# A change to a kernel

A Trainium2 kernel in raw Bass. Each change is traced through the code before it is run; then its result is given, and at the end why.

## The inputs

The reference program's inputs, by name, type and shape:

~~~text
x: float32 [2, 1024, 256]
ctx_1024: float32 [2, 77, 256]
L0_xattn_W_attn: float32 [256, 768]
L0_xattn_b_attn: float32 [768]
L0_xattn_W_proj: float32 [256, 256]
L0_xattn_b_proj: float32 [256]
L0_ffn_W_fc: float32 [1024, 256]
L0_ffn_ln_w: float32 [1024]
L0_ffn_ln_b: float32 [1024]
L0_ffn_W_proj: float32 [256, 1024]
~~~

## The kernel

This version passes the check below. Parts that the changes do not touch are left out, as marked.

~~~python
from contextlib import ExitStack
import concourse.bass as bass
from concourse import mybir
F32 = mybir.dt.float32
BF16 = mybir.dt.bfloat16
F16 = mybir.dt.float16
ALU = mybir.AluOpType
ACT = mybir.ActivationFunctionType
AX = mybir.AxisListType
B, T, D = 2, 1024, 256
MEM = 77
NH, HD = 16, 16
H = 1024
P = 128
KD = D // P
HG = 4
GB = NH // HG
NG = B * GB
S = MEM + T
KB = -(-S // P)
LAST = S - (KB - 1) * P
SP = 1104
CH = 512
NC = B * T // CH
CB = T // CH
TT = CH // P
HJ = H // P
LN_EPS = 1e-5
TERN_EPS = 1e-6
BIG = -1e30
LOWEST = -3.0e38
PAIRS = [(0, 0), (0, 1), (0, 2), (1, 0), (1, 1), (2, 0)]
KR = len(PAIRS) * HD
KM = KR + 3
BLOCKS = [[0, 3, 1, 2, 4], [0, 7, 1, 6, 2, 5, 3, 4, 8]]
STEPS = []
# ... lines 37 to 41 left out
NS = len(STEPS)
CEND = [max(s for s, st in enumerate(STEPS) if st[0] == c) for c in range(CB)]
DIAG = []
# ... lines 45 to 47 left out
NDIAG = sum(d is not None for d in DIAG)
UNITS = []
# ... lines 50 to 58 left out
NU = len(UNITS)
assert NU == NS
UA = sum(u[0] < TT for u in UNITS)
MSLOTS = max(u[1] for u in UNITS) + 1
LOADS = len(PAIRS)
MXB = 3
ROWS_AT = (0, UA + 1)
ITEMS = HG * NU + 2
PROJECT_AT = NS - 6
DEVIATIONS_AT = max(s for s in range(NS - 3) if DIAG[s])
BIAS_AT = next(s for s in range(CEND[0] + 1, NS) if DIAG[s])
FOLD_AT = HG * NU // 2 - 2 * HJ
def item(nu, h):
    return HG * nu + h + sum(nu > at for at in ROWS_AT)
def rows_item(which):
    return HG * (ROWS_AT[which] + 1) + which
PRIME, DMA_PRIME = 1, 16
PB = 4
LAG = 2
def build(nc, x, ctx_in, w_attn, b_attn, w_proj, b_proj, w_fc, ln_w, ln_b, w_out, out):
    q_scr = nc.dram_tensor("q_scr", [NG, HG, HD, 3, T], BF16).ap()
    k_scr = nc.dram_tensor("k_scr", [NG, HG, HD, 3, SP], BF16).ap()
    v_scr = nc.dram_tensor("v_scr", [NG, KB * P, 2 * HG * HD], F32).ap()
    y_scr = nc.dram_tensor("y_scr", [B, GB, P, T], F32).ap()
    r_scr = nc.dram_tensor("r_scr", [B, NH, T], F32).ap()
    m_scr = nc.dram_tensor("m_scr", [3, HG * TT, P], BF16).ap()
# ... lines 85 to 89 left out
    with ExitStack() as es:
        def sb(name, shape, dt=F32):
            return es.enter_context(nc.sbuf_tensor(name, shape, dt))
        def sem(name):
            return es.enter_context(nc.semaphore(name))
        def sems(name, n):
            return [sem(f"{name}{i}") for i in range(n)]
        ps = es.enter_context(nc.psum_tensor("ps", [P, 8, CH], F32))
# ... lines 98 to 118 left out
        stk_e = [sb(f"stk_e{i}", [P, HG, SP], BF16) for i in range(2)]
        vst = [sb(f"vst{i}", [P, KB, HG, 2 * HD]) for i in range(2)]
        probs = [sb(f"probs{i}", [P, HG, CH]) for i in range(PB)]
        window = sb("window", [P, S], BF16)
# ... lines 123 to 149 left out
        resid = [sb(f"resid{i}", [P, CH]) for i in range(2)] + [probs[3][:, i, :] for i in range(2)]
        vtile = sb("vtile", [P, TT, NH, 2 * HD])
        vctx = sb("vctx", [MEM, B, NH, 2 * HD])
        ctx_t = sb("ctx_t", [MEM, B, D])
        ctx_p = sb("ctx_p", [P, 3, B * KD, MEM], BF16)
        ctx_r = sb("ctx_r", [P, B * KD * MEM])
        den = [sb(f"den{i}", [P, NH * T // P]) for i in range(B)]
        rden = [sb(f"rden{i}", [P, NH * T // P]) for i in range(B)]
        def room(t, first, shape, dt=F32):
            v = t[:, :, :].rearrange("p a b -> p (a b)").bitcast(F32)
            a, b = shape
            words = a * b // (1 if dt == F32 else 2)
            v = v[:, first:first + words]
            return (v if dt == F32 else v.bitcast(dt)).rearrange("p (a b) -> p a b", b=b)
# ... lines 164 to 184 left out
        fc_ld, wo_ld, small_ld, qkvw_ld = sem("fc_ld"), sem("wo_ld"), sem("small_ld"), sem("qkvw_ld")
        late_ld, ctx_ld = sem("late_ld"), sem("ctx_ld")
        dve_w, dve_a, dve_b, pool_own = sem("dve_w"), sem("dve_a"), sem("dve_b"), sem("pool_own")
        const_ready, ones_ready = sem("const_ready"), sem("ones_ready")
        abs_ready, gam_full = sem("abs_ready"), sem("gam_full")
        tern_ready, wt_full, wt_read = sem("tern_ready"), sem("wt_full"), sem("wt_read")
        w2_ready, cc_full, cc_read = sem("w2_ready"), sem("cc_full"), sem("cc_read")
        ctx_full, ctx_p1, ctx_p2, ctx_p3 = sem("ctx_full"), sem("ctx_p1"), sem("ctx_p2"), sem("ctx_p3")
        ctx_st, vctx_ready = sem("ctx_st"), sem("vctx_ready")
        x_ld = sem("x_ld")
        ve_ready, rs_ready, xn_ready = sem("ve_ready"), sem("rs_ready"), sem("xn_ready")
# ... lines 196 to 216 left out
        XT = ps[:, 0:2, :]
        QK = [ps[:, 2, :], ps[:, 3, :], ps[:, 6, :], ps[:, 7, :]]
        VV = [ps[:, 4, 0:D], ps[:, 5, 0:D]]
        CT = ps[:, 6, 0:B * KD * MEM]
        WT = [ps[:, 2, :].bitcast(F16), ps[:, 3, :].bitcast(F16)]
        GAM = ps[:, 0, 0:2]
        CC = [ps[:, 0, 0:D], ps[:, 1, 0:D]]
        SC = [ps[:, 0:2, :], ps[:, 2:4, :]]
        MX = [ps[:, b, :] for b in (4, 5, 7)]
        ACC = ps[:, 6, :]
        MT = [mx[0:3 * HG * TT, 0:P // 2].bitcast(BF16) for mx in MX]
        LN = ps[:, 2:4, :]
        LN0 = ps[:, 4:6, :]
        FC = [ps[:, 4, :], ps[:, 5, :]]
        FO = ps[:, 6:8, :]
        block = es.enter_context(nc.Block())
        def not_first(n):
            return not isinstance(n, int) or n > 0
        def prime(eng, value, *signals):
            for signal in signals:
                eng.sem_inc(signal, value)
        def wait_apart(eng, *waits):
            waits = [(signal, count if isinstance(count, int) else eng.to_reg(count)) for signal, count in waits]
            eng.wait_ge(const_ready, 6)
            for signal, count in waits:
                eng.wait_ge(signal, count)
        def items_before(g, local):
            if isinstance(g, int) and g == -1 and local <= rows_item(0):
                return local
            if isinstance(g, int) and g == NG - 1:
                local -= HG * (ROWS_AT[0] + 1)
            return ITEMS * (g + 1) + local - 1
        def bank_free(g, local):
            earlier = local - MXB
            if earlier >= 0 and not (isinstance(g, int) and g == NG - 1):
                return items_before(g, earlier) + 1
            if isinstance(g, int) and g == -1:
                return 0
            return items_before(g - 1, max(k for k in range(ITEMS) if k % MXB == local % MXB)) + 1
        def wait_all(eng, *waits):
            waits = [(sig, count if isinstance(count, int) else eng.to_reg(count)) for sig, count in waits]
            for signal, count in waits:
                eng.wait_ge(signal, count)
        def occ(i, off):
            return i + off // 2
        @block.sync
        def _(sp):
            prime(sp, PRIME, *sc_full)
            def load_x(n):
                if not_first(n):
                    sp.wait_ge(xn_ready, TT * n)
                sp.dma_start(x_a[:, :, :], x_ch[n]).then_inc(x_ld, 16)
            for b in range(B):
                sp.dma_start(ctx_t[:, b, :], ctx_in[b]).then_inc(ctx_ld, 16)
            load_x(0)
            sp.dma_start(wqkv[:, :, :], w_attn.rearrange("(k p) n -> p k n", p=P)).then_inc(qkvw_ld, 16)
            sp.dma_start(bqk[:, :], b_attn[0:2 * D].rearrange("(m p) -> p m", p=P),
                         allow_slow_non_contiguous=True).then_inc(qkvw_ld, 16)
            sp.dma_start(bv[:, :], b_attn[2 * D:3 * D].partition_broadcast(P)).then_inc(qkvw_ld, 16)
            sp.dma_start(raw_fc, w_fc.rearrange("(p j) d -> p j d", j=HJ)).then_inc(fc_ld, 16)
            sp.dma_start(raw_out, w_out.rearrange("(k p) h -> p k h", p=P)).then_inc(wo_ld, 16)
            load_x(1)
            sp.dma_start(lnw[:, :], ln_w.rearrange("(p j) -> p j", j=HJ)).then_inc(small_ld, 16)
            sp.dma_start(lnb[:, :], ln_b.rearrange("(p j) -> p j", j=HJ)).then_inc(small_ld, 16)
            sp.dma_start(wpr[:, :, :], w_proj.rearrange("(k p) n -> p k n", p=P)).then_inc(late_ld, 16)
            sp.dma_start(bpr[:, :], b_proj.partition_broadcast(P)).then_inc(late_ld, 16)
            sp.wait_ge(vctx_ready, 2)
            for b in range(B):
                sp.dma_start(v_st_view[b, 0:MEM], vctx[:, b, :, :].rearrange("p (g h) d -> p g (h d)", g=GB))\
                    .then_inc(ctx_st, 16)
            for a, part_ready in enumerate((ctx_p1, ctx_p2, ctx_p3)):
                sp.wait_ge(part_ready, 1)
                sp.dma_start(k_st[:, :, a, 0:MEM].rearrange("m r t -> r m t"), ctx_p[:, a, :, :]).then_inc(ctx_st, 16)
            q_tiles = q_st.rearrange("(b k) r a (c t) -> b c k r a t", k=KD, c=CB)
            k_tiles = k_st[:, :, :, MEM:S].rearrange("(b k) r a (c t) -> b c k r a t", k=KD, c=CB)
            v_tiles = v_st_view[:, MEM:S].rearrange("b (c i p) g d -> b c i p g d", i=TT, p=P)
            def store_chunk(n, more):
                for m in range(2 * KD):
                    sp.wait_ge(p3_ready, 2 * KD * n + m + 1)
                    dst = (q_tiles if m < KD else k_tiles)[n // CB, n % CB, m % KD]
                    sp.dma_start(dst, parts[m][:, :, :]).then_inc(qk_st[m], 16)
                    if m == 1 and more:
                        load_x(n + 2)
                for tt in range(TT):
                    sp.wait_ge(v_ready, TT * n + tt + 1)
                    sp.dma_start(v_tiles[n // CB, n % CB, tt],
                                 vtile[:, tt, :, :].rearrange("p (g h) d -> p g (h d)", g=GB)).then_inc(v_st[tt], 16)
            def stored(chunks):
                for done in qk_st + v_st:
                    sp.wait_ge(done, 16 * chunks)
            def load_stack(q_dst, k_dst, g, done):
                for r, (qa, ka) in enumerate(PAIRS):
                    rows = slice(r * HD, (r + 1) * HD)
                    sp.dma_start(q_dst[rows, :, :], q_scr[g, :, :, qa, :].rearrange("h d t -> d h t")).then_inc(done, 16)
                    sp.dma_start(k_dst[rows, :, 0:S], k_scr[g, :, :, ka, 0:S].rearrange("h d t -> d h t"))\
                        .then_inc(done, 16)
            def load_values(v_dst, g, done):
                sp.dma_start(v_dst[:, 0:KB - 1, :, :].rearrange("p j h d -> p j (h d)"),
                             v_scr[g, 0:(KB - 1) * P, :].rearrange("(j p) d -> p j d", p=P)).then_inc(done, 16)
                sp.dma_start(v_dst[0:LAST, KB - 1, :, :].rearrange("p h d -> p (h d)"),
                             v_scr[g, (KB - 1) * P:S, :]).then_inc(done, 16)
            def copy_stack(par, loads, *before):
                wait_all(sp, *before, (m_ld[par], 16 * 2 * LOADS * loads))
                sp.dma_start(stq_e[par][0:KR, :, :], stq_m[par][0:KR, :, :]).then_inc(e_ld[par], 16)
                sp.dma_start(stk_e[par][0:KR, :, 0:S], stk_m[par][0:KR, :, 0:S]).then_inc(e_ld[par], 16)
            def place_max_rows(par, c, q, g):
                sp.wait_ge(mx_read, items_before(g, rows_item(1 - c)) + 1)
                sp.dma_start(m_scr.rearrange("a r t -> (a r) t"), mrows[:, :]).then_inc(mr_st, 16)
                sp.wait_ge(mr_st, 16 * q + 16)
                sp.dma_start(stq_e[par][KR:KM, :, c * CH:(c + 1) * CH],
                             m_scr.rearrange("a (h i) t -> a h (i t)", h=HG)).then_inc(mr_ld, 16)
            with sp.Fori(0, NC - 2) as n:
                store_chunk(n, True)
            assert CB == 2 and NC == B * CB
# ... lines 331 to 333 left out
            load_stack(stq_m[0], stk_m[0], 0, m_ld[0])
            with sp.Fori(NC - 2, NC) as n:
                store_chunk(n, False)
            sp.wait_ge(tern_ready, 2)
# ... lines 338 to 341 left out
            place_max_rows(0, 0, 0, -1)
            heads = y_scr.rearrange("b g (h r) t -> b (g h) r t", r=2 * HD)
            values_of = heads[:, :, 0:HD, :].rearrange("b (k h) r (c t) -> b c k h r t", k=KD, c=CB)
            wide_of = r_scr.rearrange("b (k h o) (c t) -> b c k h o t", k=KD, o=1, c=CB)
            def invert(b):
                sp.dma_start(den[b][:, :], heads[b, :, HD, :].rearrange("h (x t) -> h x t", t=P)).then_inc(den_ld, 16)
                sp.wait_ge(rden_ready, b + 1)
                sp.dma_start(r_scr[b].rearrange("h (x t) -> (h x) t", t=P), rden[b][:, :]).then_inc(rden_st, 16)
                sp.wait_ge(rden_st, 16 * b + 16)
            def load_chunk(n):
                if not_first(n):
                    sp.wait_ge(ynT_ready, n)
                for k in range(KD):
                    sp.dma_start(yraw[:, k, :], values_of[n // CB, n % CB, k]).then_inc(c_ld, 16)
                    sp.dma_start(rwide[:, k, :], wide_of[n // CB, n % CB, k].to_broadcast([NH // KD, HD, CH]))\
                        .then_inc(c_ld, 16)
                if not_first(n):
                    sp.wait_ge(xb_ready, n)
                sp.dma_start(x_a[:, :, :], x_ch[n]).then_inc(x3_ld, 16)
            def slot(i, u, more_m, more_e):
# ... lines 362 to 374 left out
                    wait_all(sp, (mx_full, items_before(g, 0)), (e_ld[u], 16 * 2 * (i + 1)))
                    load_stack(stq_m[u], stk_m[u], g + 2, m_ld[u])
                if more_e:
                    sp.wait_ge(pv_done, PB + NS * g)
                    load_values(vst[1 - u], g + 1, vs_ld[1 - u])
                sp.wait_ge(y_ready[0], PRIME + g + 1)
                sp.dma_start(y_scr[g // GB, g % GB, :, 0:CH], ystage[0][:, :]).then_inc(y_st[0], 16)
                if more_e:
                    place_max_rows(1 - u, 0, 2 * g + 2, g)
                else:
                    load_chunk(1)
                sp.wait_ge(y_ready[1], PRIME + g + 1)
                sp.dma_start(y_scr[g // GB, g % GB, :, CH:T], ystage[1][:, :]).then_inc(y_st[1], 16)
            with sp.Fori(0, NG // 2 - 1) as i:
                slot(i, 0, True, True)
                slot(i, 1, True, True)
            slot(NG // 2 - 1, 0, False, True)
            slot(NG // 2 - 1, 1, False, False)
            for c in range(CB):
                sp.wait_ge(y_st[c], DMA_PRIME + 16 * NG)
            invert(1)
            def store(n):
                for pair in range(TT // 2):
                    tiles = slice(2 * pair, 2 * pair + 2)
                    sp.wait_ge(o_ready, TT * n + 2 * pair + 2)
                    sp.dma_start(out_ch[n][:, tiles, :], o_t[:, tiles, :]).then_inc(o_st, 16)
            with sp.Fori(2, NC) as n:
                load_chunk(n)
                store(n - 2)
            store(NC - 2)
            store(NC - 1)
            sp.wait_ge(o_st, DMA_PRIME + 32 * NC)
        @block.gpsimd
        def _(pool):
            for t in (ident, identh, identt):
                pool.memset(t[:, :], 0.0).then_inc(pool_own, 1)
            pool.memset(window[:, :], 0.0).then_inc(pool_own, 1)
            pool.wait_ge(pool_own, 4)
            for t in (ident, identh, identt):
                pool.affine_select(out=t[:, :], in_=t[:, :], compare_op=ALU.not_equal, fill=1.0, base=0,
                                   pattern=[[-1, P]], channel_multiplier=1).then_inc(const_ready, 1)
            pool.affine_select(out=window[:, S - P:S], in_=window[:, S - P:S], compare_op=ALU.is_ge, fill=BIG,
                               base=0, pattern=[[-1, P]], channel_multiplier=1).then_inc(const_ready, 1)
            pool.memset(ones[:, :], 1.0).then_inc(const_ready, 1)
            pool.memset(nhalf[:, :], -0.5).then_inc(pool_own, 1)
            pool.memset(mean_w[:, :], 1.0 / (H * D)).then_inc(const_ready, 1)
            pool.memset(vtile[:, :, :, HD:2 * HD].rearrange("p i h d -> p (i h) d"), 1.0).then_inc(ones_ready, 1)
            pool.memset(vctx[:, :, :, HD:2 * HD], 1.0).then_inc(vctx_ready, 1)
            for c in range(CB):
                pool.memset(mpart[c][:, :, :, :], LOWEST).then_inc(ones_ready, 1)
            pool.memset(w2[:, :, D:D + 2], 1.0 / H).then_inc(ones_ready, 1)
            pool.wait_ge(pool_own, 5)
            pool.wait_ge(ctx_p2, 1)
            pool.tensor_tensor(ctx_p[:, 2, :, :].rearrange("p m t -> p (m t)"), ctx_r[:, :],
                               ctx_p[:, 1, :, :].rearrange("p m t -> p (m t)"), ALU.subtract).then_inc(ctx_p3, 1)
            def token_deviations(n):
                pool.wait_ge(ve_ready, n + 1)
                pool.tensor_tensor(rs[:, :], ve[:, :], nhalf[:, :], ALU.pow).then_inc(rs_ready, 1)
            def third_parts(n):
                for m in range(2 * KD):
                    pool.wait_ge(p2_ready, 2 * KD * n + m + 1)
                    pool.tensor_tensor(parts[m][:, 2, :], resid[m][:, :], parts[m][:, 1, :],
                                       ALU.subtract).then_inc(p3_ready, 1)
            token_deviations(0)
            with pool.Fori(0, NC - 1) as n:
                token_deviations(n + 1)
                third_parts(n)
            third_parts(NC - 1)
            pool.wait_ge(small_ld, 32)
            pool.wait_ge(wt_read, 2 * KD)
            pool.tensor_tensor(w2[:, :, 0:D], wT, lnw[:, :].rearrange("p (j o) -> p j o", o=1).to_broadcast([P, HJ, D]),
                               ALU.mult).then_inc(w2_ready, 1)
            pool.tensor_copy(lnb_wide, lnb[:, :].rearrange("p (j o) -> p j o", o=1).to_broadcast([P, HJ, P]))\
                .then_inc(w2_ready, 1)
            def with_bias(n):
                pool.wait_ge(x3_ld, 16 * n + 16)
                if not_first(n):
                    pool.wait_ge(x2_ready, 2 * n)
                pool.tensor_tensor(xb[:, :, :], x_a[:, :, :],
                                   bpr[:, :].rearrange("p (o d) -> p o d", o=1).to_broadcast([P, TT, D]),
                                   ALU.add).then_inc(xb_ready, 1)
            def deviations(n):
                pool.wait_ge(ve3, n + 1)
                pool.tensor_tensor(rs[:, :], ve[:, :], nhalf[:, :], ALU.pow).then_inc(rs3, 1)
            def slot(i, u, last=False):
                g = 2 * i + u
                for s, (c, j, col, tok, w) in enumerate(STEPS):
                    if DIAG[s] is None:
                        continue
                    a, dw = DIAG[s]
                    rows = P if j < KB - 1 else LAST
                    for k in range(2):
                        wait_apart(pool, (pr_ready[k], PRIME + NS * g + s + 1))
                        part = probs[(NS * u + s) % PB][0:rows, 2 * k:2 * k + 2, a:a + dw]
                        pool.affine_select(out=part, in_=part, compare_op=ALU.is_ge, fill=0.0,
                                           base=tok + a + MEM - P * j, pattern=[[0, 2], [1, dw]],
                                           channel_multiplier=-1).then_inc(sel_ready[k], 1)
                    if last and s == BIAS_AT:
                        pool.wait_ge(late_ld, 32)
                        with_bias(0)
                    if last and s == DEVIATIONS_AT:
                        deviations(0)
            with pool.Fori(0, NG // 2 - 1) as i:
                slot(i, 0)
                slot(i, 1)
            slot(NG // 2 - 1, 0)
            slot(NG // 2 - 1, 1, last=True)
            pool.wait_ge(cc_read, 2)
            def hidden_deviations(n, pair):
                pool.wait_ge(ve4, 2 * n + pair + 1)
                pool.tensor_tensor(rs_h[pair][:, :], ve_h[pair][:, :], nhalf[:, 0:2], ALU.pow).then_inc(rs4, 1)
            def squares(n):
                for j in range(HG):
                    pool.wait_ge(gel_ready, HJ * n + j + 1)
                    pool.tensor_tensor(sq[0][:, j, :], gel[j], gel[j], ALU.mult).then_inc(sq_ready[0], 1)
            def add_squares(n):
                pool.wait_ge(ssq_ready, 2 * n + 2)
                if not_first(n):
                    pool.wait_ge(fo_full, 2 * n)
                pool.tensor_tensor(ssq[:, :], halves[0][:, :], halves[1][:, :], ALU.add).then_inc(ssq_sum, 1)
            def with_c2(n):
                if not_first(n):
                    pool.wait_ge(o_ready, TT * n)
                pool.tensor_tensor(x2c[:, :, :], x2[:, :, :],
                                   c2[:, :].rearrange("p (o d) -> p o d", o=1).to_broadcast([P, TT, D]),
                                   ALU.add).then_inc(x2c_ready, 1)
            squares(0)
            with_c2(0)
            with pool.Fori(1, NC) as n:
                with_bias(n)
                add_squares(n - 1)
# ... lines 506 to 514 left out
        def _(act):
            prime(act, PB, pv_done)
            prime(act, DMA_PRIME, *y_st)
            act.wait_ge(ctx_full, 1)
            act.activation(ctx_p[:, 0, :, :].rearrange("p m t -> p (m t)"), CT, ACT.Copy).then_inc(ctx_p1, 1)
            def turned_chunk(n):
                act.wait_ge(xT_full, n + 1)
                if not_first(n):
                    act.wait_ge(v_full, TT * n)
                for k in range(KD):
                    act.activation(xnT[:, k, :], XT[:, k, :], ACT.Copy).then_inc(xT_evac, 1)
            def first_parts(n):
                for m in range(2 * KD):
                    act.wait_ge(qk_full, 2 * KD * n + m + 1)
                    if not_first(n):
                        act.wait_ge(qk_st[m], 16 * n)
                    act.activation(parts[m][:, 0, :], QK[m], ACT.Identity, bias=bqk[:, m:m + 1]).then_inc(p1_ready, 1)
            def turned_weights(which):
                for k in range(KD):
                    act.wait_ge(wt_full, KD * which + k + 1)
                    src = WT[k % 2].rearrange("p (j c) -> p j c", c=P)
                    dst = fcT[:, k, :, :] if which == 0 else wT[:, :, k * P:(k + 1) * P]
                    act.activation(dst, src, ACT.Copy).then_inc(wt_read, 1)
            def absolute_sums(which):
                act.wait_ge((fc_ld, wo_ld)[which], 16)
                act.activation(tern_b[:, which * HJ * D:(which + 1) * HJ * D],
                               (raw_fc, raw_out)[which].rearrange("p a b -> p (a b)"), ACT.Abs,
                               accum_out=gam[:, which:which + 1]).then_inc(abs_ready, 1)
# ... lines 543 to 547 left out
            turned_chunk(1)
            with act.Fori(1, NC - 1) as n:
                first_parts(n)
                turned_chunk(n + 1)
# ... lines 552 to 556 left out
                act.activation(stk_e[par][KR:KM, :, :].rearrange("r h s -> r (h s)"),
                               ones[KR:KM, 0:1].to_broadcast([KM - KR, HG * SP]), ACT.Copy).then_inc(ones_ready, 1)
            for which, dst in enumerate((c1, c2)):
                act.wait_ge(cc_full, which + 1)
                act.activation(dst[:, :], CC[which], ACT.Copy, scale=(-1.0, 1.0)[which]).then_inc(cc_read, 1)
            def high_parts(n, bank):
                act.wait_ge(ln_full, n + 1)
                for k in range(KD):
                    act.activation(hi[:, k, :], bank[:, k, :], ACT.Copy).then_inc(hi_ready, 1)
            def slot(i, u, last=False):
                g = 2 * i + u
                def save(c):
                    act.wait_ge(pv_done, PB + NS * g + CEND[c] + 1)
                    act.wait_ge(y_st[c], DMA_PRIME + 16 * g)
                    act.activation(ystage[c][:, :], ACC, ACT.Copy).then_inc(y_ready[c], 1)
                for s, (c, j, col, tok, w) in enumerate(STEPS):
                    rows = P if j < KB - 1 else LAST
                    if last and s == NS - 1:
                        high_parts(0, LN0)
                    for k in range(2):
                        act.wait_ge(sc_full[k], PRIME + NS * g + s + 1)
                        act.wait_ge(pv_done, NS * g + s + 1)
                        act.activation(probs[(NS * u + s) % PB][0:rows, 2 * k:2 * k + 2, 0:w], SC[k][0:rows, :, 0:w],
                                       ACT.Exp, scale=HD ** -0.5).then_inc(pr_ready[k], 1)
                    if s == CEND[0] + LAG:
                        save(0)
                save(1)
            with act.Fori(0, NG // 2 - 1) as i:
                slot(i, 0)
                slot(i, 1)
            slot(NG // 2 - 1, 0)
            slot(NG // 2 - 1, 1, last=True)
            def hidden(n):
                for j in range(HJ + 1):
                    if j < HJ:
                        act.wait_ge(fc_full, HJ * n + j + 1)
                        act.activation(gel[j], FC[j % 2], ACT.Gelu).then_inc(gel_ready, 1)
                    if j > HG:
                        act.wait_ge(gel_ready, HJ * n + j)
                        act.activation(sq[1][:, j - 1 - HG, :], gel[j - 1], ACT.Square).then_inc(sq_ready[1], 1)
            hidden(0)
            with act.Fori(1, NC) as n:
                high_parts(n, LN)
                hidden(n)
        @block.vector
        def _(dve):
            prime(dve, DMA_PRIME, o_st)
            own = [0]
            def chain(ins, signal=dve_w):
                own[0] += 1
                ins.then_inc(signal, 1)
                dve.wait_ge(signal, own[0])
            dve.wait_ge(ctx_ld, 16 * B)
            dve.tensor_copy(vctx[:, :, :, 0:HD], ctx_t[:, :, :].rearrange("p b (h d) -> p b h d", d=HD))\
                .then_inc(vctx_ready, 1)
            dve.wait_ge(ctx_p1, 1)
            flat = [ctx_p[:, a, :, :].rearrange("p m t -> p (m t)") for a in range(3)]
            chain(dve.tensor_tensor(ctx_r[:, :], CT, flat[0], ALU.subtract))
            dve.tensor_copy(flat[1], ctx_r[:, :]).then_inc(ctx_p2, 1)
            def token_statistics(n):
                dve.wait_ge(x_ld, 16 * n + 16)
                for tt in range(TT):
                    dve.bn_stats(stats[:, tt, :], x_a[:, tt, :]).then_inc(dve_a, 1)
                wait_apart(dve, (dve_a, 2 * TT * n + TT))
                for tt in range(TT):
                    dve.bn_aggr(mv[:, tt, :], stats[:, tt, :]).then_inc(dve_a, 1)
                dve.wait_ge(dve_a, 2 * TT * n + 2 * TT)
                dve.tensor_scalar(ve[:, :], mv[:, :, 1], LN_EPS, None, ALU.add).then_inc(ve_ready, 1)
            def normalise_tokens(n):
                dve.wait_ge(rs_ready, n + 1)
                if not_first(n):
                    dve.wait_ge(xT_full, n)
                for tt in range(TT):
                    dve.tensor_scalar(xn[:, tt, :], x_a[:, tt, :], mv[:, tt, 0:1], rs[:, tt:tt + 1],
                                      ALU.subtract, ALU.mult).then_inc(xn_ready, 1)
            def second_parts(n, tiles):
                for m in tiles:
                    dve.wait_ge(p1_ready, 2 * KD * n + m + 1)
                    if not_first(n):
                        dve.wait_ge(p3_ready, 2 * KD * (n - 1) + m + 1)
                    dve.scalar_tensor_tensor(resid[m][:, :], QK[m], bqk[:, m:m + 1], parts[m][:, 0, :],
                                             ALU.add, ALU.subtract).then_inc(r_ready, 1)
                    dve.wait_ge(r_ready, 2 * KD * n + m + 1)
                    dve.tensor_copy(parts[m][:, 1, :], resid[m][:, :]).then_inc(p2_ready, 1)
            def value_tiles(n, tiles):
                for tt in tiles:
                    dve.wait_ge(v_full, TT * n + tt + 1)
                    if not_first(n):
                        dve.wait_ge(v_st[tt], 16 * n)
                    dve.tensor_tensor(vtile[:, tt, :, 0:HD], VV[tt % 2].rearrange("p (h d) -> p h d", d=HD),
                                      bv[:, :].rearrange("p (h d) -> p h d", d=HD), ALU.add).then_inc(v_ready, 1)
            raw = (raw_fc, raw_out)
            def thresholds():
                dve.wait_ge(gam_full, 1)
                chain(dve.tensor_scalar(gam[:, 2:4], GAM, TERN_EPS, 0.5, ALU.add, ALU.mult))
                chain(dve.tensor_scalar(gam[:, 4:6], gam[:, 2:4], -1.0, None, ALU.mult))
            def ternarise(which):
                r2 = raw[which].rearrange("p a b -> p (a b)")
                dst = (tern_fcv, tern_outv)[which]
                chain(dve.tensor_scalar(tern_a, r2, gam[:, 4 + which:5 + which], None, ALU.is_lt))
                dve.scalar_tensor_tensor(dst.rearrange("p a b -> p (a b)"), r2, gam[:, 2 + which:3 + which],
                                         tern_a, ALU.is_gt, ALU.subtract).then_inc(tern_ready, 1)
                dve.wait_ge(tern_ready, which + 1)
            token_statistics(0)
            normalise_tokens(0)
            dve.wait_ge(qkvw_ld, 48)
            dve.wait_ge(ones_ready, 4)
            second_parts(0, (0, 1))
            token_statistics(1)
            second_parts(0, (2, 3))
            value_tiles(0, (0, 1))
            normalise_tokens(1)
            value_tiles(0, (2, 3))
            thresholds()
            def chunk(n):
                token_statistics(n + 1)
                second_parts(n, (0, 1))
                normalise_tokens(n + 1)
                second_parts(n, (2, 3))
                value_tiles(n, range(TT))
            with dve.Fori(1, NC - 2) as n:
                chunk(n)
            ternarise(0)
            chunk(NC - 2)
            ternarise(1)
            second_parts(NC - 1, range(2 * KD))
            value_tiles(NC - 1, range(TT))
            def unit(G, nu):
                qi, slot_, key, w = UNITS[nu]
                c, ti = qi // TT, qi % TT
                start = S - (MEM + P * (qi + 1)) + key
                for h in range(HG):
                    local = item(nu, h)
                    wait_apart(dve, (mx_full, items_before(G - 1, local) + 1))
                    dve.tensor_tensor_reduce(junk[local % MXB][:, 0:w], MX[local % MXB][:, 0:w], window[:, start:start + w],
                                             1.0, LOWEST, ALU.add, ALU.max, mpart[c][:, h, ti, slot_:slot_ + 1])\
                        .then_inc(mx_read, 1)
            def split_max(G, c):
                q = CB * G + c
                dve.wait_ge(mx_read, items_before(G - 1, item((UA if c == 0 else NU) - 1, HG - 1)) + 1)
                dve.tensor_reduce(negm[:, :], mpart[c][:, :, :, :], AX.X, ALU.max, negate=True).then_inc(dve_b, 1)
                dve.wait_ge(dve_b, 4 * q + 1)
                dve.tensor_copy(mparts[:, 0, :], negm[:, :]).then_inc(dve_b, 1)
                dve.wait_ge(dve_b, 4 * q + 2)
                dve.tensor_tensor(mres[:, :], negm[:, :], mparts[:, 0, :], ALU.subtract).then_inc(dve_b, 1)
                dve.wait_ge(dve_b, 4 * q + 3)
                dve.tensor_copy(mparts[:, 1, :], mres[:, :]).then_inc(dve_b, 1)
                dve.wait_ge(dve_b, 4 * q + 4)
                dve.tensor_tensor(mparts[:, 2, :], mres[:, :], mparts[:, 1, :], ALU.subtract).then_inc(mp_ready, 1)
            def rows_out(q, which, g):
                dve.wait_ge(mx_full, items_before(g, rows_item(which)) + 1)
                if not_first(q):
                    dve.wait_ge(mr_st, 16 * q)
                dve.tensor_copy(mrows[:, :], MT[rows_item(which) % MXB]).then_inc(mx_read, 1)
            def invert(b):
                dve.wait_ge(den_ld, 16 * b + 16)
                dve.reciprocal(rden[b][:, :], den[b][:, :]).then_inc(rden_ready, 1)
            def max_pass(G, first_rows):
                for nu in range(NU):
                    unit(G, nu)
                    if nu == ROWS_AT[0] and first_rows is not None:
                        rows_out(first_rows, 0, G - 1)
                    if nu == UA - 1:
                        split_max(G, 0)
                    if nu == ROWS_AT[1]:
                        rows_out(CB * G, 1, G - 1)
                        if isinstance(G, int) and G == NG - 1:
                            invert(0)
                split_max(G, 1)
            dve.wait_ge(const_ready, 6)
            max_pass(0, None)
            with dve.Fori(0, NG // 2 - 1) as i:
                for u in range(2):
                    max_pass(2 * i + u + 1, CB * (2 * i + u) + 1)
            max_pass(NG - 1, CB * (NG - 2) + 1)
            rows_out(CB * (NG - 1) + 1, 0, NG - 1)
            def normalise(n):
                dve.wait_ge(c_ld, 16 * 2 * KD * (n + 1))
                if not_first(n):
                    dve.wait_ge(pj_full, 2 * n)
                dve.tensor_tensor(ynT, yraw, rwide, ALU.mult).then_inc(ynT_ready, 1)
            def second_norm(n):
# ... lines 739 to 755 left out
                for tt in range(TT):
                    dve.tensor_scalar(xn[:, tt, :], x2[:, tt, :], mv[:, tt, 0:1], rs[:, tt:tt + 1],
                                      ALU.subtract, ALU.mult).then_inc(xn3, 1)
            def low_parts(n, bank):
                for k in range(KD):
                    dve.wait_ge(hi_ready, KD * n + k + 1)
                    dve.tensor_tensor(lo[:, k, :], bank[:, k, :], hi[:, k, :], ALU.subtract).then_inc(lo_ready, 1)
            def sum_squares(n, half):
                if half == 0 and not_first(n):
                    dve.wait_ge(ssq_sum, n)
                dve.wait_ge(sq_ready[half], HG * n + HG)
                dve.tensor_reduce(halves[half][:, :], sq[half][:, :, :].rearrange("p j t -> p t j"), AX.X,
                                  ALU.add).then_inc(ssq_ready, 1)
            def finish(n, pair):
# ... lines 770 to 780 left out
                dve.scalar_tensor_tensor(ve_h[pair][:, :], moments[pair][:, :, 1], LN_EPS, msq[pair][:, :],
                                         ALU.add, ALU.subtract).then_inc(ve4, 1)
                dve.scalar_tensor_tensor(t1[:, 1, :], c1[:, :], moments[pair][:, 1, 0:1], FO[:, 1, 0:D],
                                         ALU.mult, ALU.add).then_inc(fo_read, 1)
# ... lines 785 to 795 left out
            invert(1)
            with dve.Fori(1, NC) as n:
                normalise(n)
                sum_squares(n - 1, 0)
# ... lines 800 to 809 left out
        def _(pe):
            prime(pe, PRIME, *pr_ready, *y_ready, fo_read)
            pe.wait_ge(const_ready, 6)
            pe.wait_ge(ctx_ld, 16 * B)
            for b in range(B):
                for k in range(KD):
                    m = b * KD + k
                    ins = pe.transpose(CT[:, m * MEM:(m + 1) * MEM], ctx_t[:, b, k * P:(k + 1) * P],
                                       ident[0:MEM, 0:MEM])
            ins.then_inc(ctx_full, 1)
            def turn_chunk(n):
                for tt in range(TT):
                    pe.wait_ge(xn_ready, TT * n + tt + 1)
                    for k in range(KD):
                        ins = pe.transpose(XT[:, k, tt * P:(tt + 1) * P], xn[:, tt, k * P:(k + 1) * P], ident[:, :])
                ins.then_inc(xT_full, 1)
            def queries_keys(n):
                pe.wait_ge(xT_evac, KD * n + KD)
                for m in range(2 * KD):
                    if not_first(n):
                        pe.wait_ge(r_ready, 2 * KD * (n - 1) + m + 1)
                    for k in range(KD):
                        ins = pe.matmul(QK[m], wqkv[:, k, m * P:(m + 1) * P], xnT[:, k, :],
                                        start=(k == 0), stop=(k == KD - 1))
                    ins.then_inc(qk_full, 1)
            def values(n, tiles):
                for tt in tiles:
                    if not_first(n) or tt >= 2:
                        pe.wait_ge(v_ready, TT * n + tt - 1)
                    for k in range(KD):
                        ins = pe.matmul(VV[tt % 2], xnT[:, k, tt * P:(tt + 1) * P], wqkv[:, k, 2 * D:3 * D],
                                        start=(k == 0), stop=(k == KD - 1))
                    ins.then_inc(v_full, 1)
            def mean_weights():
                pe.wait_ge(xT_evac, KD * 2)
                pe.wait_ge(abs_ready, 2)
                pe.matmul(GAM, mean_w[:, :], gam[:, 0:2], start=True, stop=True).then_inc(gam_full, 1)
            def turn_weights(r):
                which, k = r // KD, r % KD
                pe.wait_ge(tern_ready, which + 1)
                if r >= 2:
                    pe.wait_ge(wt_read, r - 1)
                for j in range(HJ):
                    src = tern_fcv[:, j, k * P:(k + 1) * P] if which == 0 else tern_outv[:, k, j:H:HJ]
                    ins = pe.transpose(WT[r % 2][:, j * P:(j + 1) * P], src, identt[:, :])
                ins.then_inc(wt_full, 1)
            def fold_norm(r):
                which, j = r // HJ, r % HJ
                if j == 0:
                    pe.wait_ge(w2_ready, which + 1)
                lhs, rhs = (ones[:, :], w2[:, j, 0:D]) if which == 0 else (lnb_wide[:, j, :], wT[:, j, :])
                ins = pe.matmul(CC[which], lhs, rhs, start=(j == 0), stop=(j == HJ - 1))
                if j == HJ - 1:
                    ins.then_inc(cc_full, 1)
            turn_chunk(0)
            pe.wait_ge(qkvw_ld, 48)
            queries_keys(0)
            values(0, range(TT))
            turn_chunk(1)
            mean_weights()
            with pe.Fori(1, NC - 1) as n:
                queries_keys(n)
                values(n, range(TT))
                turn_chunk(n + 1)
            queries_keys(NC - 1)
            values(NC - 1, range(TT))
            def bank_wait(g, local):
                free = bank_free(g, local)
                if not_first(free):
                    pe.wait_ge(mx_read, free)
            def max_head(G, par, nu, h):
                qi, slot_, key, w = UNITS[nu]
                local = item(nu, h)
                bank_wait(G - 1, local)
                pe.matmul(MX[local % MXB][:, 0:w], stq_m[par][0:KR, h, qi * P:(qi + 1) * P],
                          stk_m[par][0:KR, h, key:key + w], start=True, stop=True).then_inc(mx_full, 1)
            def turn_rows(q, which, g):
                local = rows_item(which)
                wait_apart(pe, (mx_read, bank_free(g, local)), (mp_ready, q + 1))
                pe.transpose(MT[local % MXB], mparts[:, :, :].rearrange("p a r -> p (a r)"), identh[:, :])\
                    .then_inc(mx_full, 1)
            def project(n):
                if isinstance(n, int):
                    pe.wait_ge(late_ld, 32)
                pe.wait_ge(ynT_ready, n + 1)
                for tt in range(TT):
                    if not_first(n) and tt % 2 == 0:
                        pe.wait_ge(gel_ready, HJ * n - 1 + tt // 2)
                    for k in range(KD):
                        ins = pe.matmul(FC[tt // 2][:, (tt % 2) * D:(tt % 2 + 1) * D], ynT[:, k, tt * P:(tt + 1) * P],
                                        wpr[:, k, :], start=(k == 0), stop=(k == KD - 1), skip_group_check=True)
                    if tt % 2 == 1:
                        ins.then_inc(pj_full, 1)
            def turn_norm(n, bank):
                for tt in range(TT):
                    pe.wait_ge(xn3, TT * n + tt + 1)
                    for k in range(KD):
                        ins = pe.transpose(bank[:, k, tt * P:(tt + 1) * P], xn[:, tt, k * P:(k + 1) * P], ident[:, :])
                ins.then_inc(ln_full, 1)
            def slot(i, u, more):
                g = 2 * i + u
                pe.wait_ge(e_ld[u], 16 * 2 * (i + 1))
                pe.wait_ge(vs_ld[u], 16 * 2 * (i + 1))
                if more:
                    pe.wait_ge(m_ld[1 - u], 16 * 2 * LOADS * (occ(i, u + 1) + 1))
                def pv(s):
                    c, j, col, tok, w = STEPS[s]
                    rows = P if j < KB - 1 else LAST
                    if j == 0:
# ... lines 919 to 971 left out
            pe.wait_ge(ones_ready, 6)
            with pe.Fori(0, NG // 2 - 1) as i:
                slot(i, 0, True)
                slot(i, 1, True)
# ... lines 976 to 978 left out
            def hidden(n):
                pe.wait_ge(hi_ready, KD * n + KD)
                pe.wait_ge(lo_ready, KD * n + KD)
                for j in range(HJ):
                    if j >= 2:
                        pe.wait_ge(gel_ready, HJ * n + j - 1)
                    for k in range(KD):
                        for part in (hi, lo):
                            ins = pe.matmul(FC[j % 2], fcT[:, k, j, :], part[:, k, :],
                                            start=(k == 0 and part is hi), stop=(k == KD - 1 and part is lo))
                    ins.then_inc(fc_full, 1)
            def second(n, tt):
                if tt == 0:
                    pe.wait_ge(gel_ready, HJ * n + HJ)
                if tt % 2 == 0:
                    pe.wait_ge(fo_read, PRIME + 2 * n + tt // 2)
                for j in range(HJ):
                    pe.matmul(FO[:, tt % 2, 0:D + 1], gel[j][:, tt * P:(tt + 1) * P], w2[:, j, 0:D + 1],
                              start=(j == 0), stop=(j == HJ - 1), skip_group_check=True)
            def mean_squares(n, pair):
                if pair == 0:
                    pe.wait_ge(ssq_sum, n + 1)
                for t in range(2):
                    tt = 2 * pair + t
                    ins = pe.matmul(FO[:, t, D + 1:D + 2], ssq[:, tt * P:(tt + 1) * P], w2[:, 0, D:D + 1],
                                    start=False, stop=True, skip_group_check=True)
                ins.then_inc(fo_full, 1)
            hidden(0)
            pe.wait_ge(y_ready[1], PRIME + NG)
            with pe.Fori(1, NC) as n:
                project(n)
                second(n - 1, 0)
# ... lines 1011 to 1021 left out
_INS = ["x", "ctx_1024", "L0_xattn_W_attn", "L0_xattn_b_attn", "L0_xattn_W_proj", "L0_xattn_b_proj",
        "L0_ffn_W_fc", "L0_ffn_ln_w", "L0_ffn_ln_b", "L0_ffn_W_proj"]
def kernel(**inputs):
    import numpy as _np
    import concourse.bacc as _bacc
    from concourse import mybir as _mybir
    from concourse.bass_utils import run_bass_kernel_spmd as _run
    nc = _bacc.Bacc("TRN2", target_bir_lowering=False, num_devices=1)
    arrays, args = {}, []
    for name in _INS:
        a = _np.ascontiguousarray(inputs[name])
        arrays[f"in_{name}"] = a
        args.append(nc.dram_tensor(f"in_{name}", a.shape, _mybir.dt.from_np(a.dtype), kind="ExternalInput").ap())
    args.append(nc.dram_tensor("out_0", (B, T, D), F32, kind="ExternalOutput").ap())
# ... lines 1036 to 1039 left out
~~~

## The check

Each version is built for the chip and then run in the instruction-level simulator with its race detector on. The run must end, and the outputs must be finite and agree with the reference within bounds. A version can fail by a data race, a semaphore race, a deadlock, NaN or inf, wrong values, a read of memory that it has not written, or a refusal by the build. The simulator fills memory that was never written with NaN and refuses most reads of bytes that still belong to an earlier tile.

## Change 1, to the kernel above

~~~diff
--- before.py
+++ after.py
@@ -266,9 +266,9 @@
                 if not_first(n):
                     sp.wait_ge(xn_ready, TT * n)
                 sp.dma_start(x_a[:, :, :], x_ch[n]).then_inc(x_ld, 16)
+            load_x(0)
             for b in range(B):
                 sp.dma_start(ctx_t[:, b, :], ctx_in[b]).then_inc(ctx_ld, 16)
-            load_x(0)
             sp.dma_start(wqkv[:, :, :], w_attn.rearrange("(k p) n -> p k n", p=P)).then_inc(qkvw_ld, 16)
             sp.dma_start(bqk[:, :], b_attn[0:2 * D].rearrange("(m p) -> p m", p=P),
                          allow_slow_non_contiguous=True).then_inc(qkvw_ld, 16)
@@ -606,13 +606,6 @@
                 own[0] += 1
                 ins.then_inc(signal, 1)
                 dve.wait_ge(signal, own[0])
-            dve.wait_ge(ctx_ld, 16 * B)
-            dve.tensor_copy(vctx[:, :, :, 0:HD], ctx_t[:, :, :].rearrange("p b (h d) -> p b h d", d=HD))\
-                .then_inc(vctx_ready, 1)
-            dve.wait_ge(ctx_p1, 1)
-            flat = [ctx_p[:, a, :, :].rearrange("p m t -> p (m t)") for a in range(3)]
-            chain(dve.tensor_tensor(ctx_r[:, :], CT, flat[0], ALU.subtract))
-            dve.tensor_copy(flat[1], ctx_r[:, :]).then_inc(ctx_p2, 1)
             def token_statistics(n):
                 dve.wait_ge(x_ld, 16 * n + 16)
                 for tt in range(TT):
@@ -659,6 +652,13 @@
                 dve.wait_ge(tern_ready, which + 1)
             token_statistics(0)
             normalise_tokens(0)
+            dve.wait_ge(ctx_ld, 16 * B)
+            dve.tensor_copy(vctx[:, :, :, 0:HD], ctx_t[:, :, :].rearrange("p b (h d) -> p b h d", d=HD))\
+                .then_inc(vctx_ready, 1)
+            dve.wait_ge(ctx_p1, 1)
+            flat = [ctx_p[:, a, :, :].rearrange("p m t -> p (m t)") for a in range(3)]
+            chain(dve.tensor_tensor(ctx_r[:, :], CT, flat[0], ALU.subtract))
+            dve.tensor_copy(flat[1], ctx_r[:, :]).then_inc(ctx_p2, 1)
             dve.wait_ge(qkvw_ld, 48)
             dve.wait_ge(ones_ready, 4)
             second_parts(0, (0, 1))
@@ -674,7 +674,7 @@
                 normalise_tokens(n + 1)
                 second_parts(n, (2, 3))
                 value_tiles(n, range(TT))
-            with dve.Fori(1, NC - 2) as n:
+            for n in range(1, NC - 2):
                 chunk(n)
             ternarise(0)
             chunk(NC - 2)
@@ -863,6 +863,7 @@
                     ins.then_inc(cc_full, 1)
             turn_chunk(0)
             pe.wait_ge(qkvw_ld, 48)
+            pe.wait_ge(ctx_p2, 1)
             queries_keys(0)
             values(0, range(TT))
             turn_chunk(1)
~~~

### Trace

1. The hunks in the diff's order:
   - SP: `load_x(0)` is issued before the two `ctx_t` loads. This touches `x_a`, `ctx_t`, `x_ld` and `ctx_ld`.
   - DVE: the context block is removed from the head of the program. It touches `vctx`, `ctx_t`, `ctx_p`, `ctx_r`, `CT` in bank 6, `ctx_ld`, `vctx_ready`, `ctx_p1`, `dve_w` and `ctx_p2`.
   - DVE: the same block reappears after `normalise_tokens(0)`.
   - DVE: `with dve.Fori(1, NC - 2)` becomes a Python loop.
   - PE: `pe.wait_ge(ctx_p2, 1)` is added before `queries_keys(0)`.

2. SP order. `load_x(0)` skips its wait because `not_first(0)` is false. It alone brings `x_ld` to 16, and the two context loads still bring `ctx_ld` to 32. Readers wait for `x_ld` 16 and `ctx_ld` `16 * B` = 32. These are full totals, which the Trainium skill's DMA page says mean that all the data has landed. The destinations differ, so the swap closes.

3. Waits that left the head of DVE's program: `ctx_ld` 32, `ctx_p1` 1 and the `dve_w` wait inside `chain`. Does `token_statistics(0)` need any of them? It waits `x_ld` 16, runs four `bn_stats`, then `wait_apart(dve, (dve_a, 4))`. That also needs `const_ready` 6: three identities, the window, `ones` and `mean_w`. Pool issues all six before its `ctx_p2` wait, and they depend only on `pool_own` 4. Four `bn_aggr` bring `dve_a` to 8, then `ve` is written and `ve_ready` becomes 1. This function completes.

4. `normalise_tokens(0)` begins with `dve.wait_ge(rs_ready, n + 1)`, so it needs `rs_ready` 1. Who supplies it? The printed producer is Pool's `token_deviations`: `pool.tensor_tensor(rs[:, :], ve[:, :], nhalf[:, :], ALU.pow).then_inc(rs_ready, 1)`. `rs_ready` is in none of the printed `prime` calls. Does Pool reach `token_deviations(0)` at this point?

5. Pool's order is: memsets and selects, `pool.wait_ge(pool_own, 5)`, `pool.wait_ge(ctx_p2, 1)`, the subtraction with `ctx_p3`, and only then `token_deviations(0)`. `pool_own` reaches 5 with `nhalf`. `ctx_p2` is raised by one printed instruction, DVE's `dve.tensor_copy(flat[1], ctx_r[:, :]).then_inc(ctx_p2, 1)`. After the change that copy stands behind `normalise_tokens(0)` in DVE's stream.

6. The values at the standstill: DVE waits for `rs_ready` 1 and sees 0; Pool waits for `ctx_p2` 1 and sees 0. DVE cannot reach the copy, and Pool cannot reach the `pow`. Each engine has its own instruction stream, and the Trainium skill's big-picture page has engines synchronise through semaphores, so nothing lets either stream pass its wait. Could another engine break the cycle? ACT raises `ctx_p1` after `ctx_full`, which PE reaches from `const_ready` 6 and `ctx_ld` 32, but `ctx_p1` is not what DVE is waiting for. The cycle stands whatever the DMA timing. In the old order DVE raised `ctx_p2` before `token_statistics(0)`, needing only `ctx_ld`, `CT` and `ctx_p1`, so Pool was free.

7. The engines that follow. PE passes the `CT` transposes and stops in `turn_chunk(0)` at `xn_ready` 1, which DVE's normalisation never raises. The new `pe.wait_ge(ctx_p2, 1)` lies behind that. SP stops at `load_x(1)`, which needs `xn_ready` 4. ACT stops at or before `xT_full` 1.

8. Is the new PE wait sound by itself? `CT` and `QK[2]` share bank 6. DVE's subtraction reads `CT` and is waited for through `dve_w` 1 before the copy that raises `ctx_p2`; ACT's read of `CT` precedes `ctx_p1`, which DVE awaited. So `ctx_p2` 1 covers both readers before `QK[2]` is written. It closes that hazard, but execution does not reach it.

9. Python loop. `NC` = 2·1024/512 = 4, so `range(1, 2)` gives one trip, `chunk(1)`. With an int 1, `not_first` is true, and the counts are numbers: `token_statistics(2)` waits `x_ld` 48, `normalise_tokens(2)` waits `rs_ready` 3. They equal the values the old loop gave. `chain` is not called inside `chunk`, so `own` is unaffected, and the context chain still takes `own` 1 ahead of `thresholds()`. This closes.

10. Before the standstill, do any moved accesses race? DVE's executed part touches `x_a`, `stats`, `mv` and `ve`, each behind `x_ld`, `dve_a` or `ve_ready`. Pool's executed memsets write constants and ones in other regions. Neither stream reaches the moved `vctx`, `ctx_p` or `ctx_r` operations. No earlier fault appears in the printed lines.

11. Ranking: the cycle between DVE at `rs_ready` 1 and Pool at `ctx_p2` 1 is certain on every schedule and is met in the first chunk. The other hunks close. The forecast is a deadlock near the start of the run, with all engines soon stopped behind it.

Verdict before the run: it deadlocks (chance of passing: 2 in 100).

### Result

The version deadlocked.

~~~text
DeadlockException: Deadlock detected!
simulate(): machine quiescent with 34 timeline(s) still parked — deadlock:
  core 0 I-1095: parked on SemWait { wait: SyncWait { sync_type: semaphore, id: 130, ant_name: Some("xT_full"), wait_mode: sem_ge_imm, wait_value: Some(1), wait_reg: None }, receive_overhead_ns: 8 }
  core 0 I-1727: parked on SemWait { wait: SyncWait { sync_type: semaphore, id: 128, ant_name: Some("rs_ready"), wait_mode: sem_ge_imm, wait_value: Some(1), wait_reg: None }, receive_overhead_ns: 7 }
[cut]
~~~

## Trying a fix

Steps 5 and 6 already found this cycle. `rs_ready` 1 in the message is DVE's wait; `xT_full` 1 is the ACT wait of step 7. The rest is cut, so Pool's `ctx_p2` wait is not shown. `token_deviations(0)` must precede that wait on Pool.

~~~diff
--- before.py
+++ after.py
@@ -425,7 +425,4 @@
             pool.memset(w2[:, :, D:D + 2], 1.0 / H).then_inc(ones_ready, 1)
             pool.wait_ge(pool_own, 5)
-            pool.wait_ge(ctx_p2, 1)
-            pool.tensor_tensor(ctx_p[:, 2, :, :].rearrange("p m t -> p (m t)"), ctx_r[:, :],
-                               ctx_p[:, 1, :, :].rearrange("p m t -> p (m t)"), ALU.subtract).then_inc(ctx_p3, 1)
             def token_deviations(n):
                 pool.wait_ge(ve_ready, n + 1)
@@ -437,4 +434,7 @@
                                        ALU.subtract).then_inc(p3_ready, 1)
             token_deviations(0)
+            pool.wait_ge(ctx_p2, 1)
+            pool.tensor_tensor(ctx_p[:, 2, :, :].rearrange("p m t -> p (m t)"), ctx_r[:, :],
+                               ctx_p[:, 1, :, :].rearrange("p m t -> p (m t)"), ALU.subtract).then_inc(ctx_p3, 1)
             with pool.Fori(0, NC - 1) as n:
                 token_deviations(n + 1)
~~~

Pool now raises `rs_ready` to 1 with only `pool_own` 5 and `ve_ready` 1 behind it, so DVE reaches the context block and raises `ctx_p2`, which frees Pool and PE. No count changes, and `nhalf` is still awaited. The subtraction keeps its `ctx_p2` wait. The remaining risk is a fault that the standstill hid: bank 6 passing from `CT` to `QK[2]`, the unrolled chunk, or an alias in the left-out lines. The printed waits cover the first two. Chance of passing: 90 in 100.

The patched version passed the check.

The run confirms that no deadlock is left in the simulator and that the outputs agree; the patched version was not run on a chip. The patch cures the fault and adds no order beyond need. Pool's context subtraction, and so `ctx_p3`, now comes after the first `pow`; the whole change is kept. Another place to mend would be DVE, with its context block ahead of `normalise_tokens(0)`, which gives up part of the move.

## Why change 1 failed

The deciding rule, from the code and the message, is that a wait ends only when its increment runs, and an increment behind a wait on its own engine runs only after that wait ends. In the passing kernel the same Pool wait was safe because DVE raised `ctx_p2` before `token_statistics(0)`. A chip would hang too (not run): the Trainium skill's hang page names unsatisfiable waits as a cause.

The trace in hindsight. The forecast was right; steps 4 to 6 decided it, and they hold. The recounts agree: `const_ready` is three identities, window, `ones` and `mean_w`, so 6; `pool_own` is 4, then 5 with `nhalf`; `dve_a` goes 4, then 8; `NC` is 4, so the loop makes one trip, with `x_ld` 48 and `rs_ready` 3. Step 7 left ACT "at or before `xT_full` 1" because lines are left out there; the message's `xT_full` park fits the later end. The patched version's pass supports the closing of the SP swap, the Python loop and the PE wait, which it keeps, though no run tested one of them alone. No second fault showed.

To carry over. When a block that raises a semaphore is moved later on one engine past a wait, check whether that wait's producer stands, on its own engine, behind a wait that needs the moved block's semaphore, directly or through the waits of other engines.
